# A change to a kernel

A Trainium2 kernel in raw Bass. Each change is traced through the code before it is run; then its result is given, and at the end why.

## The inputs

From the reference program:

~~~python
kernel_name = 'mk_gnn_preln_d2_gnn_r8_91cdb6'
~~~

The reference program's inputs, by name, type and shape:

~~~text
x: float32 [6250, 128]
src: int32 [206250]
dst: int32 [206250]
edge_attr_50: float32 [206250, 50]
edge_type_3: int32 [206250]
node_type_3: int32 [6250]
L0_gnn_emb_table: float32 [3, 128]
L0_gnn_W: float32 [3, 128, 128]
L0_gnn_att_src: float32 [3, 128]
L0_gnn_att_dst: float32 [3, 128]
L0_gnn_bias: float32 [3, 128]
L1_gnn_fW1: float32 [50, 128]
L1_gnn_fb1: float32 [128]
L1_gnn_fW2: float32 [128, 128]
L1_gnn_fb2: float32 [128]
L1_gnn_dW: float32 [128, 128]
L1_gnn_db: float32 [128]
L1_gnn_uW1: float32 [128, 128]
L1_gnn_ub1: float32 [128]
L1_gnn_uW2: float32 [128, 128]
L1_gnn_ub2: float32 [128]
~~~

## The kernel

This version passes the check below. Parts that the changes do not touch are left out, as marked.

~~~python
import numpy as np
import concourse.bass as bass
from concourse import mybir
from contextlib import ExitStack
N, D, NT, RBF = 6250, 128, 3, 50
E = 206250
P = 128
CH = 6
UE = CH * P
SL = 6
NU = -(-E // (UE * SL)) * SL
TURNS = NU // SL
EP = NU * UE
W = 32
KEYS = NT * W
# ... lines 16 to 18 left out
GN = G * P
NP = TILES * P
NW = NP + W
PASSES = NP // W
ROW = 132
TQ = NU // 3
SLOPE = 0.2
EPS = 1e-5
STEP = 2.0 ** 50
# ... lines 28 to 34 left out
class Held:
    def __init__(self, nc, ctx):
        sb = lambda name, shape, dt=fp32: ctx.enter_context(nc.sbuf_tensor(name, shape, dt))
        self.cst = sb("cst", [P, 4 * P + KEYS + 1])
# ... lines 39 to 43 left out
        self.iota = c[:, 4 * P:4 * P + KEYS]
        self.kind = c[:, 4 * P + KEYS:]
        self.rows_w = sb("rows_w", [P, NT, 64])
        self.dst = sb("dst", [P, NU, CH], u16)
        self.key = sb("key", [P, NU, CH], bf16)
        self.ubase = sb("ubase", [P, NU])
        self.base = sb("base", [P, NU])
        self.base_i = sb("base_i", [P, NU], i32)
# ... lines 52 to 55 left out
def constants():
    c = np.zeros((P, 4 * P + KEYS + 1), np.float32)
# ... lines 58 to 61 left out
    c[:, 4 * P:4 * P + KEYS] = np.arange(KEYS)
    c[:, 4 * P + KEYS] = np.arange(P)
# ... lines 64 to 71 left out
def prepare(nc, h, a, acc, state, typ, table):
    with ExitStack() as ctx:
        sb = lambda name, shape, dt=fp32: ctx.enter_context(nc.sbuf_tensor("pr_" + name, shape, dt))
        pb = lambda name, n=1024: ctx.enter_context(nc.psum_tensor("pr_" + name, [P, n], fp32))
        sem = lambda name: ctx.enter_context(nc.semaphore("pr_" + name))
        raw = sb("raw", [P, NU, CH], i32)
        lim, col = sb("lim", [P, 2, NU]), sb("col", [P, 2, 3])
        span, top = sb("span", [P, NU]), sb("top", [P, 1])
        wt, att, emb = sb("wt", [P, NT, D]), sb("att", [P, 2 * NT]), sb("emb", [3, D])
        score = sb("score", [P, 2 * NT])
# ... lines 82 to 86 left out
        (cst_in, dst_in, typ_in, w_in, att_in, emb_in, nt_in) = (sem(k) for k in "cst_in dst_in typ_in w_in att_in emb_in nt_in".split())
        x_in, out_done, rows_free = ([sem(f"{k}{s}") for s in range(2)] for k in ("x_in", "out_done", "rows_free"))
        (s_lims, s_dst, s_turned, s_cols, s_spread, s_steps, s_weights, s_score, s_const, s_filled, s_onehot, s_emb, s_stats, s_var, s_dev,
         s_inv, s_shift, s_relu, s_feat, s_turn, s_xt, s_scores, s_acc, s_as, s_begun, s_blank) = (sem(k) for k in (
             "lims dst turned cols spread steps weights score const filled onehot emb stats var dev inv shift relu feat turn xt scores acc as begun blank").split())
        block = ctx.enter_context(nc.Block())
        @block.sync
        def _(sp):
            def types(g):
                sp.dma_start(nt_i[:, :], a["node_type_3"][0:1, bass.ds(g * GN, GN)].to_broadcast([3, GN])).then_inc(nt_in, 16)
# ... lines 97 to 100 left out
            sp.dma_start(raw[:, :, :], a["dst"][:, :, :]).then_inc(dst_in, 16)
            sp.dma_start(x[:, 1, :, :], a["x"][1, :, :, :]).then_inc(x_in[1], 16)
            sp.dma_start(wt[:, :, :], a["w_t"][:, :, :]).then_inc(w_in, 16)
# ... lines 104 to 108 left out
            sp.wait_ge(s_dst, 2)
            sp.dma_start(raw[:, :, :], a["edge_type_3"][:, :, :]).then_inc(typ_in, 16)
# ... lines 111 to 120 left out
        def _(pool):
            pool.sem_inc(rows_free[0], 1)
            pool.sem_inc(rows_free[1], 1)
            for k, (part, value) in enumerate(((state[0:64, :, NP:NW], 0.0), (acc[:, :, NP:NW], 0.0), (state[64:P, :, :], 1.0))):
# ... lines 125 to 141 left out
        def _(pe):
# ... lines 143 to 152 left out
            def scores(g, first):
# ... lines 154 to 156 left out
                for t in range(G):
                    last = nc.tensor.matmul(ps_s[:, 8 + NT * t:8 + NT * t + NT], xt[:, t * P:(t + 1) * P], score[:, 0:NT], start=True, stop=True)
# ... lines 159 to 161 left out
            pe.wait_ge(w_in, 16)
# ... lines 163 to 173 left out
            last.then_inc(s_turned, 1)
            turn(0, 0)
            embeddings(1)
            pe.wait_ge(s_score, 1)
            scores(0, True)
            pe.wait_ge(s_cols, 2)
            for k in range(2):
                for q in range(3):
                    last = nc.tensor.matmul(ps_l[:, k * 512 + q * TQ:k * 512 + (q + 1) * TQ],
                                            col[0:TQ, k, q:q + 1].to_broadcast([TQ, P]), h.ident[0:TQ, 0:TQ],
# ... lines 184 to 197 left out
        def _(act):
            def finish_group(g, s):
                act.wait_ge(s_xt, g + 1)
                nc.scalar.copy(acc[:, :, bass.ds(g * GN, GN)], xt[:, :].unsqueeze(1).to_broadcast([P, NT, GN])).then_inc(s_acc, 1)
                act.wait_ge(s_scores, g + 1)
                nc.scalar.copy(rows[:, s, :, D:D + NT], ps_s[:, 8:8 + NT * G].rearrange("p (t k) -> p t k", k=NT)).then_inc(s_as, 1)
            def group(g, s, first):
                act.wait_ge(s_var, g + 1)
                nc.scalar.activation(dev[:, :], moments[:, :, 1], ACT.Sqrt, bias=eps[:, :]).then_inc(s_dev, 1)
                act.wait_ge(s_shift, g + 1)
                for t in range(G):
                    last = nc.scalar.activation(relu[:, t, :], x[:, s, t, :], ACT.Relu, bias=shift[:, t:t + 1], scale=inv[:, t:t + 1])
# ... lines 210 to 216 left out
        def _(dve):
            def normalised(g, s, count, first):
# ... lines 219 to 221 left out
                nc.vector.tensor_tensor(rows[:, s, :, 0:D], relu[:, :, :], ps_e[:, 0:GN].rearrange("p (t f) -> p t f", t=G), ALU.add).then_inc(s_feat, 1)
            def turned(g, first):
                dve.wait_ge(s_turn, g + 1)
                if not first:
                    dve.wait_ge(s_acc, g)
                    dve.wait_ge(s_scores, g)
                nc.vector.tensor_copy(xt[:, :], ps_x[:, 0:GN]).then_inc(s_xt, 1)
            def group(g, s, count, before, first=False):
# ... lines 230 to 234 left out
                nc.vector.tensor_scalar(nt1h[:, :], nt_i[:, :], h.kind[0:3, :], None, ALU.is_equal).then_inc(s_onehot, 1)
# ... lines 236 to 247 left out
                nc.vector.scalar_tensor_tensor(out=shift[:, :], in0=moments[:, :, 0], scalar=-1.0, in1=inv[:, :],
                                               op0=ALU.mult, op1=ALU.mult).then_inc(s_shift, 1)
                if before:
                    turned(g - 1, before[-1])
# ... lines 252 to 258 left out
            nc.vector.tensor_reduce(out=lim[:, 0, :], in_=raw[:, :, :], op=ALU.min, axis=AX.X).then_inc(s_dst, 1)
            nc.vector.tensor_reduce(out=lim[:, 1, :], in_=raw[:, :, :], op=ALU.max, axis=AX.X).then_inc(s_lims, 1)
            nc.vector.tensor_copy(h.dst[:, :, :], raw[:, :, :]).then_inc(s_dst, 1)
            dve.wait_ge(s_weights, 1)
            nc.vector.tensor_copy(score[:, :], ps_s[:, 0:2 * NT]).then_inc(s_score, 1)
            dve.wait_ge(s_score, 1)
            dve.wait_ge(s_blank, 1)
            nc.vector.tensor_copy(h.rows_w[:, :, 0], score[:, NT:2 * NT])
            nc.vector.tensor_tensor(h.rows_w[:, :, 32], score[:, 0:NT], score[:, NT:2 * NT], ALU.add)
            group(1, 1, 0, (0, 0, True))
            dve.wait_ge(s_turned, 1)
# ... lines 270 to 273 left out
            nc.vector.tensor_copy(typ[:, :, :], raw[:, :, :])
# ... lines 275 to 280 left out
            nc.vector.tensor_copy(h.ubase[:, :], ps_l[:, 0:NU]).then_inc(s_steps, 1)
            dve.wait_ge(s_steps, 1)
            nc.vector.tensor_tensor(span[:, :], ps_l[:, 512:512 + NU], h.ubase[:, :], ALU.subtract).then_inc(s_steps, 1)
# ... lines 284 to 287 left out
            nc.vector.tensor_scalar(h.wide[:, :], top[:, :], W - 0.5, None, ALU.is_gt).then_inc(s_steps, 1)
            dve.wait_ge(s_steps, 4)
            nc.vector.tensor_scalar(h.narrow[:, :], h.wide[:, :], -1.0, 1.0, ALU.mult, ALU.add)
            nc.vector.tensor_scalar(h.passes[:, :], h.wide[:, :], PASSES - 1.0, 1.0, ALU.mult, ALU.add)
            turned(g, False)
STEPS = 8
def start_pass(nc, dve, h, r, steps, key_ready, begun, rel, typ=None, less_key=None):
    done = [0]
    def link(ins):
        done[0] += 1
        ins.then_inc(steps, 1)
        dve.wait_ge(steps, r * STEPS + done[0])
    link(nc.vector.tensor_tensor(h.base[:, :], h.ubase[:, :], h.narrow[:, :].to_broadcast([P, NU]), ALU.mult))
    link(nc.vector.tensor_tensor(h.base[:, :], h.base[:, :], h.sweep[:, :].to_broadcast([P, NU]), ALU.add))
    nc.vector.tensor_copy(h.base_i[:, :], h.base[:, :])
    link(nc.vector.tensor_tensor(rel, h.dst[:, :, :], h.base[:, :].unsqueeze(2).to_broadcast([P, NU, CH]), ALU.subtract))
    link(nc.vector.scalar_tensor_tensor(out=h.sweep[:, :], in0=h.wide[:, :], scalar=float(W), in1=h.sweep[:, :], op0=ALU.mult, op1=ALU.add))
    link(nc.vector.tensor_scalar(h.key[:, :, :], rel, -0.5, None, ALU.is_gt))
    link(nc.vector.scalar_tensor_tensor(out=h.key[:, :, :], in0=rel, scalar=W - 0.5, in1=h.key[:, :, :], op0=ALU.is_lt, op1=ALU.mult))
    if typ is not None:
        link(nc.vector.scalar_tensor_tensor(out=rel, in0=typ[:, :, :], scalar=float(W), in1=rel, op0=ALU.mult, op1=ALU.add))
    link(nc.vector.scalar_tensor_tensor(out=rel, in0=rel, scalar=1.0, in1=h.key[:, :, :], op0=ALU.add, op1=ALU.mult))
    if typ is None:
        done[0] += 1
        dve.sem_inc(steps, 1)
    assert done[0] == STEPS
    if less_key is not None:
        nc.vector.tensor_scalar(less_key, rel, -1.0, -STEP, ALU.add, ALU.mult).then_inc(key_ready, 1)
    else:
        nc.vector.tensor_scalar(h.key[:, :, :], rel, -1.0, None, ALU.add).then_inc(key_ready, 1)
    dve.wait_ge(key_ready, r + 1)
    dve.sem_inc(begun, 1)
def pass_count(eng, h):
    return eng.value_load(h.passes[0:1, 0:1], min_val=1, max_val=PASSES)
def bases(nc, engine, h, first, count):
    return nc.values_load_multi_w_load_instructions(h.base_i[0:1, bass.ds(first, count)], engines=[engine],
                                                    min_val=0, max_val=N,
                                                    skip_runtime_bounds_check_because="a destination is a node, a padding edge's is N")[1]
# ... lines 326 to 353 left out
def gather_units(pool, h, table, xg, width, idx, idx_in, gathered, xg_free, pool_turn):
    with pool.Fori(0, pass_count(pool, h)) as r:
        with pool.Fori(0, TURNS) as i:
            for s in range(SL):
# ... lines 358 to 360 left out
                pool.sem_inc(pool_turn, 1)
# ... lines 362 to 367 left out
def attention_edges(nc, h, a, acc, state, typ, table, den, project):
    with ExitStack() as ctx:
        sb = lambda name, shape, dt=fp32: ctx.enter_context(nc.sbuf_tensor("ae_" + name, shape, dt))
        pb = lambda name, n=512: ctx.enter_context(nc.psum_tensor("ae_" + name, [P, n], fp32))
        sem = lambda name: ctx.enter_context(nc.semaphore("ae_" + name))
        idx = [sb(f"idx{v}", [P, LOAD * CH], i32) for v in range(LOADS)]
        xg = sb("xg", [P, XS, CH, ROW])
        oh3, pick = sb("oh3", [P, CH, NT], bf16), sb("pick", [P, CH, NT])
        sc = sb("sc", [P, 2, CH])
        less_key = sb("less_key", [P, NU, CH])
        off = sb("off", [P, 2, CH, KEYS], bf16)
        e = sb("e", [P, 3, CH * KEYS])
        by_chunk = [e[:, q, :].rearrange("p (c k) -> p c k", c=CH) for q in range(3)]
        by_half = [e[:, q, :].rearrange("p (h k) -> p h k", h=2) for q in range(3)]
        rel = e[:, :, :].rearrange("p a k -> p (a k)")[:, 0:NU * CH].rearrange("p (u c) -> p u c", c=CH)
        upper = sb("upper", [P, CH * KEYS])
        high, high_k = sb("high", [P, KEYS]), sb("high_k", [KEYS, 1])
        rise = sb("rise", [64, 2, KEYS])
        ps_tz, ps_c, ps_m = pb("ps_tz"), pb("ps_c"), pb("ps_m")
        ps_a = [pb(f"ps_a{b}") for b in range(2)]
        ps_y = pb("ps_y", 1024)
        ps_z = ps_tz[:, P:P + KEYS]
        HALF = CH // 2 * KEYS
        scores = ps_y[:, :].rearrange("p (h k) -> p h k", h=2)[:, :, 0:HALF]
        less_max, rescale = ps_m[:, 0:KEYS], ps_m[:, KEYS:2 * KEYS]
        idx_in = [sem(f"idx_in{v}") for v in range(LOADS)]
# ... lines 394 to 402 stand in the diff
        def kv(ap):
            return ap.rearrange("p (t n) -> p t n", t=NT)
        @block.sync
        def _(sp):
            first_indices(sp, a, idx, idx_in)
            project.load(sp, a)
            load_indices(sp, a, h, idx, idx_in, gathered, landed)
            sp.wait_ge(merged, 1)
            for t in range(NT):
                sp.dma_start(den[:, t, :], state[64:65, t, 0:NP].rearrange("o (p c) -> o p c", p=P)).then_inc(den_out, 16)
            sp.wait_ge(den_out, 16 * NT)
        @block.gpsimd
        def _(pool):
            gather_units(pool, h, table, xg, ROW, idx, idx_in, gathered, xg_free, pool_turn)
        @block.scalar
        def _(act):
            act.sem_inc(row_out, NT)
            with act.Fori(0, GROUPS) as g:
                for t in range(NT):
                    act.wait_ge(row_ps, g * NT + t + 1)
                    for k in range(2):
                        last = nc.scalar.copy(state[0:64, t, bass.ds(g * GN + k * (GN // 2), GN // 2)], row_banks[t][k][0:64, 0:GN // 2])
                    last.then_inc(row_out, 1)
            with act.Fori(0, pass_count(act, h)) as r:
                def exps(n, s):
                    act.wait_ge(s_sub, n)
                    nc.scalar.activation(e[:, s % 3, :], e[:, s % 3, :], ACT.Exp).then_inc(s_e, 1)
                def rescales(n):
                    act.wait_ge(s_less, n)
                    nc.scalar.activation(rescale, rescale, ACT.Exp).then_inc(s_rescale, 1)
                def uppers(n):
                    act.wait_ge(s_masked, n)
                    nc.scalar.activation(upper[:, :].rearrange("p (h k) -> p h k", h=2), scores, ACT.Relu, scale=1.0 - SLOPE).then_inc(s_upper, 1)
                def raw(n, s, fresh):
                    if not fresh:
                        act.wait_ge(s_leaky, n - 1)
                    act.wait_ge(s_dst, n)
                    act.wait_ge(s_score, n)
                    for c in range(CH):
                        last = nc.scalar.activation(scores[:, c // 3, c % 3 * KEYS:(c % 3 + 1) * KEYS], ps_c[:, 0:KEYS], ACT.Identity,
                                                    bias=sc[:, s % 2, c:c + 1])
                    last.then_inc(s_raw, 1)
# ... lines 445 to 452 stand in the diff
                        lag1, lag2 = not (first and s < 1), not (first and s < 2)
                        if lag2:
                            rescales(n - 2)
                        if lag1:
                            uppers(n - 1)
                        if lag2:
                            exps(n - 2, s - 2)
                        elsewhere(s, i * SL + s)
                        raw(n, s, first and s == 0)
                act.wait_ge(key_ready, r + 1)
                turns(act, turn)
                n = (r + 1) * NU
                rescales(n - 1)
                uppers(n)
                exps(n - 1, SL - 2)
                rescales(n)
                exps(n, SL - 1)
        @block.tensor
        def _(pe):
            pe.sem_inc(xg_free, XS)
            with pe.Fori(0, GROUPS) as g:
                for t in range(NT):
                    pe.wait_ge(row_out, g * NT + t + 1)
                    for k in range(2):
                        last = nc.tensor.matmul(row_banks[t][k][0:64, 0:GN // 2], h.rows_w[:, t, :],
                                                acc[:, t, bass.ds(g * GN + k * (GN // 2), GN // 2)], start=True, stop=True)
# ... lines 479 to 482 left out
            with pe.Fori(0, pass_count(pe, h)) as r:
                def sums(n, s, fresh):
                    pe.wait_ge(s_e, n)
                    if not fresh:
                        pe.wait_ge(s_den, n - 2)
                    for c in range(CH):
                        last = nc.tensor.matmul(ps_a[s % 2][:, 0:KEYS], xg[:, s % XS, c, 0:D], by_chunk[s % 3][:, c, :], start=(c == 0), stop=(c == CH - 1))
                    last.then_inc(xg_free, 1)
                def totals(n, s, chunks):
                    for c in chunks:
                        last = nc.tensor.matmul(ps_a[s % 2][64:65, KEYS:2 * KEYS], h.ones[:, 0:1], by_chunk[s % 3][:, c, :], start=(c == 0), stop=(c == CH - 1))
                    if CH - 1 in chunks:
                        last.then_inc(s_sum, 1)
                def turned(n):
                    pe.wait_ge(s_high, n)
                    nc.tensor.transpose(ps_tz[0:KEYS, 0:P], high[:, :], h.ident).then_inc(s_turned, 1)
                def targets(n, base, fresh):
                    if not fresh:
                        pe.wait_ge(s_raw, n - 1)
                    nc.tensor.matmul(kv(ps_c[:, 0:KEYS]), h.ones[0:1, :], state[0:1, :, bass.ds(base, W)], start=True, stop=True).then_inc(s_dst, 1)
                def highest_row(n):
                    pe.wait_ge(s_highk, n)
                    nc.tensor.matmul(ps_z[0:65, 0:KEYS], high_k[:, :].to_broadcast([KEYS, 65]), h.ident[0:KEYS, 0:KEYS],
                                     start=True, stop=True).then_inc(s_z, 1)
                def maxima(n):
                    pe.wait_ge(s_rise, n)
                    nc.tensor.matmul(ps_m[:, 0:2 * KEYS], h.less_row32[0:64, :], rise[:, :, :].rearrange("p a k -> p (a k)"),
                                     start=True, stop=True).then_inc(s_less, 1)
                def turn(i, first):
                    base = bases(nc, mybir.EngineType.PE, h, i * SL, SL)
                    for s in range(SL):
# ... lines 514 to 523 left out
                        targets(n, base[s], first and s == 0)
                        if lag2:
                            sums(n - 2, s - 2, first and s < 4)
                        if lag1:
                            turned(n - 1)
                pe.wait_ge(key_ready, r + 1)
                pe.sem_inc(begun, 1)
                turns(pe, turn)
                n = (r + 1) * NU
                highest_row(n - 1)
                totals(n - 2, SL - 3, range(CH))
                maxima(n - 1)
                sums(n - 1, SL - 2, False)
                turned(n)
                highest_row(n)
                totals(n - 1, SL - 2, range(CH))
                maxima(n)
                sums(n, SL - 1, False)
                totals(n, SL - 1, range(CH))
        @block.vector
        def _(dve):
            nc.vector.memset(rise[:, :, :], 0.0).then_inc(rise_zero, 1)
            with dve.Fori(0, pass_count(dve, h)) as r:
                def types(unit):
                    of = typ[:, bass.ds(unit, 1), :].rearrange("p o c -> p (o c)")
                    nc.vector.tensor_tensor(oh3[:, :, :], of.unsqueeze(2).to_broadcast([P, CH, NT]),
                                            h.iota[:, 0:NT].unsqueeze(1).to_broadcast([P, CH, NT]), ALU.is_equal).then_inc(s_oh, 1)
                def score(n, s, i):
                    dve.wait_ge(gathered[s % XS], GI * (PER * (r * TURNS + i) + s // XS + 1))
                    dve.wait_ge(s_oh, n)
                    nc.vector.tensor_tensor(pick[:, :, :], oh3[:, :, :], xg[:, s % XS, :, D:D + NT], ALU.mult).then_inc(s_pick, 1)
# ... lines 555 to 561 stand in the diff
                def leaky(n, s):
                    dve.wait_ge(s_upper, n)
                    nc.vector.scalar_tensor_tensor(out=by_half[s % 3], in0=scores, scalar=SLOPE, in1=upper[:, :].rearrange("p (h k) -> p h k", h=2),
                                                   op0=ALU.mult, op1=ALU.add).then_inc(s_leaky, 1)
                def highest(n, s):
                    dve.wait_ge(s_leaky, n)
                    nc.vector.tensor_reduce(out=high[:, :], in_=by_chunk[s % 3].rearrange("p c k -> p k c"), op=ALU.max, axis=AX.X).then_inc(s_high, 1)
# ... lines 569 to 585 stand in the diff
                                            ALU.add).then_inc(s_sub, 1)
# ... lines 587 to 604 stand in the diff
                    if weigh:
                        highest_key(n - 2)
                    if look:
# ... lines 608 to 614 stand in the diff
                        subtract(n - 2, s - 2)
                    if merge:
                        add_sums(n - 3, s - 3, base(3))
                    if weigh:
                        scale(n - 2, base(2), fresh and s == 2)
                    if chain:
                        leaky(n - 1, s - 1)
                        highest(n - 1, s - 1)
                def turn(i, first):
                    back = 0 if first else 3
                    base = bases(nc, mybir.EngineType.DVE, h, i * SL - back, SL - 1 + back)
                    for s in range(SL):
                        step((r * TURNS + i) * SL + s + 1, s, i, i * SL + s, lambda k: base[s + back - k],
                             [k for k in range(4) if not first or k <= s], first)
                start_pass(nc, dve, h, r, steps, key_ready, begun, rel, typ, less_key[:, :, :])
                with dve.If(r < 1), dve.Fori(0, GROUPS) as g:
                    dve.wait_ge(row_out, NT * g + 2 * NT)
                    own = state[32:33, :, bass.ds(g * GN, GN)]
                    nc.vector.scalar_tensor_tensor(out=own, in0=own, scalar=SLOPE, in1=own, op0=ALU.mult, op1=ALU.max).then_inc(row_max, 1)
                turns(dve, turn)
# ... lines 635 to 641 stand in the diff
    def __init__(self, nc, ctx):
        sb = lambda name, shape: ctx.enter_context(nc.sbuf_tensor("pj_" + name, shape, fp32))
        self.w, self.dw = sb("w", [P, NT, D]), sb("dw", [P, D])
        self.loaded = ctx.enter_context(nc.semaphore("pj_loaded"))
    def load(self, sp, a):
        sp.dma_start(self.w[:, :, :], a["L0_gnn_W"].rearrange("t i o -> i t o")).then_inc(self.loaded, 16)
        sp.dma_start(self.dw[:, :], a["L1_gnn_dW"][:, :]).then_inc(self.loaded, 16)
class Sources:
    def __init__(self, nc, ctx):
        self.idx = [ctx.enter_context(nc.sbuf_tensor(f"ce_idx{v}", [P, LOAD * CH], i32)) for v in range(LOADS)]
        self.idx_in = [ctx.enter_context(nc.semaphore(f"ce_idx_in{v}")) for v in range(LOADS)]
HALVES = ((0, 4), (4, G))
def finish_attention(nc, h, a, acc, den, rden, table, y, project, sources):
    with ExitStack() as ctx:
        sb = lambda name, shape, dt=fp32: ctx.enter_context(nc.sbuf_tensor("fa_" + name, shape, dt))
        pb = lambda name: ctx.enter_context(nc.psum_tensor("fa_" + name, [P, 1024], fp32))
        sem = lambda name: ctx.enter_context(nc.semaphore("fa_" + name))
        r, bias, total, db = sb("r", [P, NT, NP // P]), sb("bias", [P, NT, D]), sb("total", [P, 2, D]), sb("db", [P, D])
        inv_den, att = sb("inv_den", [P, 2, NT, GN]), sb("att_sum", [P, 2, NT, GN])
        x, relu, hd = sb("x", [P, 3, G, D]), sb("relu", [P, 2, G, D]), sb("hd", [P, 2, G, D])
        stats, moments = sb("stats", [P, G, 6]), sb("moments", [P, G, 2])
        dev, inv, shift, eps = sb("dev", [P, G]), sb("inv", [P, G]), sb("shift", [P, G]), sb("eps", [P, 1])
        ht = sb("ht", [P, GN])
        ps_o, ps_h, ps_m = [pb(f"ps_o{s}") for s in range(2)], pb("ps_h"), pb("ps_m")
        x_in, d_in, stored = ([sem(f"{k}{s}") for s in range(n)] for k, n in (("x_in", 3), ("d_in", 2), ("stored", 2)))
        (s_inverted, rden_out, biases_in, epsilon, s_bias, s_xb, s_att, s_out, s_x1, s_stats, s_var,
         s_dev, s_inv, s_shift, s_relu, s_y, s_turned, s_ht, s_hd, s_hdc) = (sem(k) for k in (
             "inverted rden_out biases_in eps bias xb att out x1 stats var dev inv shift relu y "
             "turned ht hd hdc").split())
        block = ctx.enter_context(nc.Block())
        @block.sync
        def _(sp):
            def load_den(g):
                if g > 1:
                    sp.wait_ge(s_att, g - 1)
                sp.dma_start(inv_den[:, g % 2, :, :], rden[:, g * GN:(g + 1) * GN].rearrange("(o t) n -> o t n", o=1).to_broadcast([P, NT, GN])).then_inc(d_in[g % 2], 16)
# ... lines 678 to 681 left out
            sp.dma_start(bias[:, :, :], a["L0_gnn_bias"].rearrange("(o t) f -> o t f", o=1).to_broadcast([P, NT, D])).then_inc(biases_in, 16)
            sp.dma_start(db[:, :], a["L1_gnn_db"].rearrange("(o f) -> o f", o=1).to_broadcast([P, D])).then_inc(biases_in, 16)
# ... lines 684 to 695 left out
        def _(pool):
            def add_bias(g):
                pool.wait_ge(x_in[g % 3], 16 * (g // 3) + 16)
                nc.gpsimd.tensor_tensor(x[:, g % 3, :, :], x[:, g % 3, :, :], total[:, 1, :].unsqueeze(1).to_broadcast([P, G, D]), ALU.add).then_inc(s_xb, 1)
            def add_relu(g):
                for k in range(2):
                    pool.wait_ge(s_relu, 2 * g + k + 1)
                nc.gpsimd.tensor_tensor(y[:, g, :, :], x[:, g % 3, :, :], relu[:, g % 2, :, :], ALU.add).then_inc(s_y, 1)
# ... lines 704 to 706 left out
            pool.wait_ge(s_bias, 2)
# ... lines 708 to 719 left out
        def _(pe):
# ... lines 721 to 732 left out
            def turn(g):
                for k, (a0, a1) in enumerate(HALVES):
# ... lines 735 to 739 left out
                    last.then_inc(s_turned, 1)
            def messages(g):
                for k, (a0, a1) in enumerate(HALVES):
# ... lines 743 to 745 left out
                    for j in range(a0, a1):
                        last = nc.tensor.matmul(ps_m[:, j * P:(j + 1) * P], ht[:, j * P:(j + 1) * P], project.dw[:, :], start=True, stop=True)
# ... lines 748 to 760 left out
        def _(act):
            act.wait_ge(epsilon, 1)
            for g in range(GROUPS):
                act.wait_ge(s_var, g + 1)
                nc.scalar.activation(dev[:, :], moments[:, :, 1], ACT.Sqrt, bias=eps[:, :]).then_inc(s_dev, 1)
# ... lines 766 to 768 left out
                for a0, a1 in HALVES:
                    for j in range(a0, a1):
                        last = nc.scalar.activation(relu[:, g % 2, j, :], x[:, g % 3, j, :], ACT.Relu, bias=shift[:, j:j + 1], scale=inv[:, j:j + 1])
                    last.then_inc(s_relu, 1)
                for k, (a0, a1) in enumerate(HALVES):
                    act.wait_ge(s_turned, 2 * g + k + 1)
# ... lines 775 to 778 left out
        def _(dve):
            def normalise_sums(g):
# ... lines 781 to 783 left out
                nc.vector.tensor_tensor(att[:, g % 2, :, :], acc[:, :, g * GN:(g + 1) * GN], inv_den[:, g % 2, :, :], ALU.mult).then_inc(s_att, 1)
            def store_messages(g):
# ... lines 786 to 788 left out
                nc.vector.tensor_tensor(hd[:, g % 2, :, :], ps_m[:, 0:GN].rearrange("p (t f) -> p t f", t=G),
                                        db[:, :].unsqueeze(1).to_broadcast([P, G, D]), ALU.add).then_inc(s_hdc, 1)
            def group(g):
# ... lines 792 to 794 left out
                nc.vector.tensor_tensor(xf, xf, ps_o[g % 2][:, 0:GN], ALU.add).then_inc(s_x1, 1)
# ... lines 796 to 806 left out
                nc.vector.scalar_tensor_tensor(out=shift[:, :], in0=moments[:, :, 0], scalar=-1.0, in1=inv[:, :],
                                               op0=ALU.mult, op1=ALU.mult).then_inc(s_shift, 1)
# ... lines 809 to 812 left out
            nc.vector.reciprocal(r[:, :, :], den[:, :, :]).then_inc(s_inverted, 1)
            nc.vector.memset(eps[:, :], EPS).then_inc(epsilon, 1)
            dve.wait_ge(biases_in, 32)
            nc.vector.tensor_tensor(total[:, 0, :], bias[:, 0, :], bias[:, 1, :], ALU.add).then_inc(s_bias, 1)
            dve.wait_ge(s_bias, 1)
            nc.vector.tensor_tensor(total[:, 1, :], total[:, 0, :], bias[:, 2, :], ALU.add).then_inc(s_bias, 1)
            normalise_sums(0)
            normalise_sums(1)
            for g in range(GROUPS):
                group(g)
            store_messages(GROUPS - 1)
def convolution_edges(nc, h, a, acc, update, table, sources):
    with ExitStack() as ctx:
        sb = lambda name, shape, dt=fp32: ctx.enter_context(nc.sbuf_tensor("ce_" + name, shape, dt))
        pb = lambda name, n=1024: ctx.enter_context(nc.psum_tensor("ce_" + name, [P, n], fp32))
        sem = lambda name: ctx.enter_context(nc.semaphore("ce_" + name))
        H = UE // 2
        fw1, fb1, fw2, fb2 = sb("fw1", [RBF, D]), sb("fb1", [D, 1]), sb("fw2", [D, D]), sb("fb2", [P, D])
        xg = sb("xg", [P, XS, CH, D])
        ea = sb("ea", [RBF, LOADS, LOAD * UE])
        hid = sb("hid", [P, 2, UE])
        msg = sb("msg", [P, 3, CH, D])
        hot = sb("hot", [P, 3, CH, W])
        rel = sb("rel", [P, NU, CH])
        ps_h = pb("ps_h")
        ps_f = [pb(f"ps_f{b}") for b in range(2)]
        ps_a = [pb(f"ps_a{b}", 512) for b in range(2)]
# ... lines 840 to 847 stand in the diff
            sp.dma_start(fw1[:, :], a["L1_gnn_fW1"][:, :]).then_inc(w_in, 16)
            sp.dma_start(fb1[:, :], a["L1_gnn_fb1"].rearrange("(f o) -> f o", o=1)).then_inc(w_in, 16)
            sp.dma_start(fw2[:, :], a["L1_gnn_fW2"][:, :]).then_inc(w_in, 16)
            sp.dma_start(fb2[:, :], a["L1_gnn_fb2"].rearrange("(o f) -> o f", o=1).to_broadcast([P, D])).then_inc(w_in, 16)
            update.load(sp, a)
            def attributes(r, i, v):
                sp.wait_ge(s_hid, (r * TURNS + i) * SL + LOAD * (v + 1))
                sp.dma_start(ea[:, v, :],
                             a["edge_attr_50"][:, 0:10, bass.ds((i * LOADS + v) * LOAD * UE, LOAD * UE)]).then_inc(ea_in[v], 16)
            load_indices(sp, a, h, sources.idx, sources.idx_in, gathered, sem_landed, attributes)
        @block.scalar
        def _(act):
            act.wait_ge(w_in, 64)
            with act.Fori(0, pass_count(act, h)) as r:
                def turn(i, first):
                    for s in range(SL):
                        n, b = (r * TURNS + i) * SL + s + 1, s % 2
                        act.wait_ge(s_hid, n + XS)
                        if not (first and s < 2):
                            act.wait_ge(s_flt, n - 2)
                        nc.scalar.activation(hid[:, b, :].rearrange("p (k e) -> p k e", k=2), ps_h[:, :].rearrange("p (k e) -> p k e", k=2)[:, :, 0:H],
                                             ACT.Silu, bias=fb1[:, :]).then_inc(s_act, 1)
                turns(act, turn)
        @block.gpsimd
        def _(pool):
            gather_units(pool, h, table, xg, D, sources.idx, sources.idx_in, gathered, s_msg, pool_turn)
        @block.tensor
        def _(pe):
            pe.sem_inc(s_hid, XS)
            pe.wait_ge(w_in, 64)
            with pe.Fori(0, pass_count(pe, h)) as r:
                def filters(n, s, fresh):
                    b = s % 2
                    pe.wait_ge(s_act, n)
                    if not fresh:
                        pe.wait_ge(s_msg, n - 2 + XS)
                    for c in range(CH):
                        last = nc.tensor.matmul(ps_f[b][:, c * D:(c + 1) * D], hid[:, b, c * P:(c + 1) * P], fw2[:, :], start=True, stop=True)
                    last.then_inc(s_flt, 1)
                def sums(n, s, fresh):
                    if not fresh:
                        pe.wait_ge(s_acc, n - 2)
                    pe.wait_ge(s_msg, n + XS)
                    for c in range(CH):
                        last = nc.tensor.matmul(ps_a[s % 2][:, 0:W], msg[:, s % 3, c, :], hot[:, s % 3, c, :], start=(c == 0), stop=(c == CH - 1))
                    last.then_inc(s_sum, 1)
                def turn(i, first):
                    for s in range(SL):
                        n = (r * TURNS + i) * SL + s + 1
                        if not (first and s < 1):
                            pe.wait_ge(s_act, n - 1)
                        if s % LOAD == 0:
                            pe.wait_ge(ea_in[s // LOAD], 16 * (r * TURNS + i + 1))
                        for k in range(2):
                            q = (2 * (s % LOAD) + k) * H
                            last = nc.tensor.matmul(ps_h[:, k * 512:k * 512 + H], fw1[:, :], ea[:, s // LOAD, q:q + H], start=True, stop=True)
                        last.then_inc(s_hid, 1)
                        if not (first and s < 1):
                            filters(n - 1, (s - 1) % SL, first and s < 3)
                        if not (first and s < 3):
                            sums(n - 3, (s - 3) % SL, first and s < 5)
                turns(pe, turn)
                n = (r + 1) * NU
                filters(n, SL - 1, False)
                for s in range(3):
                    sums(n - 2 + s, SL - 3 + s, False)
        @block.vector
        def _(dve):
            dve.sem_inc(s_msg, XS)
            nc.vector.memset(h.sweep[:, :], 0.0).then_inc(cleared, 1)
            nc.vector.memset(acc[:, :], 0.0).then_inc(cleared, 1)
            dve.wait_ge(cleared, 2)
            dve.wait_ge(w_in, 64)
            with dve.Fori(0, pass_count(dve, h)) as r:
# ... lines 922 to 928 stand in the diff
                    nc.vector.tensor_tensor(filt, filt, fb2[:, :].unsqueeze(1).to_broadcast([P, CH, D]), ALU.add).then_inc(s_bias, 1)
                    dve.wait_ge(s_bias, n)
                    dve.wait_ge(gathered[s % XS], GI * count)
                    nc.vector.tensor_tensor(msg[:, s % 3, :, :], filt, xg[:, s % XS, :, :], ALU.mult).then_inc(s_msg, 1)
                def merge(n, s, base, fresh):
                    dve.wait_ge(s_sum, n)
                    if not fresh:
                        dve.wait_ge(s_acc, n - 1)
                    win = bass.ds(base, W)
                    nc.vector.tensor_tensor(acc[:, win], acc[:, win], ps_a[s % 2][:, 0:W], ALU.add).then_inc(s_acc, 1)
                def turn(i, first):
                    back = 0 if first else 4
                    base = bases(nc, mybir.EngineType.DVE, h, i * SL - back, SL - 4 + back)
                    for s in range(SL):
                        t = r * TURNS + i
                        n, v = t * SL + s + 1, (s - 1) % SL
                        if not (first and s < 4):
                            merge(n - 4, (s - 4) % SL, base[s + back - 4], first and s == 4)
                        if not (first and s < 1):
                            one_hot(i * SL + s - 1, v)
                            messages(n - 1, v, PER * t + v // XS + 1 - (PER if s == 0 else 0))
                start_pass(nc, dve, h, r, steps, key_ready, begun, rel[:, :, :])
                turns(dve, turn)
                n = (r + 1) * NU
                base = bases(nc, mybir.EngineType.DVE, h, NU - 4, 4)
                merge(n - 3, SL - 4, base[0], False)
                one_hot(NU - 1, SL - 1)
                messages(n, SL - 1, PER * TURNS * (r + 1))
                for s in range(1, 4):
                    merge(n - 3 + s, SL - 4 + s, base[s], False)
                dve.wait_ge(s_acc, n)
class Update:
    def __init__(self, nc, ctx):
        sb = lambda name, shape: ctx.enter_context(nc.sbuf_tensor("up_" + name, shape, fp32))
        self.w1, self.b1, self.w2, self.b2 = sb("w1", [D, D]), sb("b1", [D, 1]), sb("w2", [D, D]), sb("b2", [P, D])
        self.loaded = ctx.enter_context(nc.semaphore("up_loaded"))
    def load(self, sp, a):
# ... lines 966 to 968 left out
        sp.dma_start(self.b2[:, :], a["L1_gnn_ub2"].rearrange("(o f) -> o f", o=1).to_broadcast([P, D])).then_inc(self.loaded, 16)
def finish(nc, h, acc, update, y, out):
    with ExitStack() as ctx:
        sb = lambda name, shape, dt=fp32: ctx.enter_context(nc.sbuf_tensor("fi_" + name, shape, dt))
        pb = lambda name: ctx.enter_context(nc.psum_tensor("fi_" + name, [P, 1024], fp32))
        sem = lambda name: ctx.enter_context(nc.semaphore("fi_" + name))
        hid = sb("hid", [P, 2, GN])
        ps_u, ps_y = [pb(f"ps_u{s}") for s in range(2)], [pb(f"ps_y{s}") for s in range(2)]
        (out_done, s_u, s_hid, s_v, s_bias, s_y) = (sem(k) for k in "out_done u hid v bias y".split())
# ... lines 978 to 987 left out
        def _(pe):
            def first_product(g, s):
                for k in range(2):
                    last = nc.tensor.matmul(ps_u[s][:, k * 512:k * 512 + half], update.w1[:, :],
                                            acc[:, bass.ds(g * GN + k * half, half)], start=True, stop=True)
                last.then_inc(s_u, 1)
            def second_product(g, s, fresh):
                pe.wait_ge(s_hid, g + 1)
                if not fresh:
                    pe.wait_ge(s_y, g - 1)
                for j in range(G):
                    last = nc.tensor.matmul(ps_y[s][:, j * P:(j + 1) * P], hid[:, s, j * P:(j + 1) * P], update.w2[:, :], start=True, stop=True)
# ... lines 1000 to 1011 left out
        def _(act):
            act.wait_ge(update.loaded, 64)
            def hidden(g, s, fresh):
                act.wait_ge(s_u, g + 1)
                if not fresh:
                    act.wait_ge(s_v, g - 1)
                nc.scalar.activation(hid[:, s, :].rearrange("p (k n) -> p k n", k=2), ps_u[s][:, :].rearrange("p (k n) -> p k n", k=2)[:, :, 0:half],
                                     ACT.Silu, bias=update.b1[:, :]).then_inc(s_hid, 1)
# ... lines 1020 to 1026 left out
        def _(dve):
            dve.wait_ge(update.loaded, 64)
            def add_bias(g):
                of = y[:, bass.ds(g, 1), :, :].rearrange("p o t f -> p (o t) f")
                nc.vector.tensor_tensor(of, of, update.b2[:, :].unsqueeze(1).to_broadcast([P, G, D]), ALU.add).then_inc(s_bias, 1)
            def add_update(g, s):
                dve.wait_ge(s_v, g + 1)
                dve.wait_ge(s_bias, g + 1)
                of = y[:, bass.ds(g, 1), :, :].rearrange("p o t f -> p (o t f)")
                nc.vector.tensor_tensor(of, of, ps_y[s][:, 0:GN], ALU.add).then_inc(s_y, 1)
# ... lines 1037 to 1042 left out
def program(nc, a, out):
# ... lines 1044 to 1046 left out
    with ExitStack() as ctx:
        h = Held(nc, ctx)
        sums = ctx.enter_context(nc.sbuf_tensor("sums", [P, NT, NW], fp32))
        den = ctx.enter_context(nc.sbuf_tensor("den", [P, NT, NP // P], fp32))
        project, sources = Project(nc, ctx), Sources(nc, ctx)
        with nc.sbuf_tensor("state", [P, NT, NW], fp32) as state, nc.sbuf_tensor("typ", [P, NU, CH], bf16) as typ:
            prepare(nc, h, a, sums, state, typ, table0)
            attention_edges(nc, h, a, sums, state, typ, table0, den, project)
        y = ctx.enter_context(nc.sbuf_tensor("y", [P, GROUPS, G, D], fp32))
        finish_attention(nc, h, a, sums, den, rden, table1, y, project, sources)
# ... lines 1057 to 1060 left out
def kernel(**inputs):
# ... lines 1062 to 1065 left out
    def by_unit(v, fill):
        return padded(np.asarray(v), EP, fill).reshape(NU, CH, P).transpose(0, 2, 1)
# ... lines 1068 to 1074 left out
    src = by_unit(given["src"], 0).reshape(NU // LOAD, LOAD, P, CH).transpose(0, 2, 1, 3)
    arrays["src"] = np.pad(src.reshape(NU // LOAD, 2, P // 2, LOAD * CH), ((0, 0), (0, 0), (0, 1), (0, 0)))
    arrays["dst"] = by_unit(given["dst"], N).transpose(1, 0, 2)
# ... lines 1078 to 1089 left out
~~~

## The check

Each version is built for the chip and then run in the instruction-level simulator with its race detector on. The run must end, and the outputs must be finite and agree with the reference within bounds. A version can fail by a data race, a semaphore race, a deadlock, NaN or inf, wrong values, a read of memory that it has not written, or a refusal by the build. The simulator fills memory that was never written with NaN and refuses most reads of bytes that still belong to an earlier tile.

## Change 1, to the kernel above

~~~diff
--- before.py
+++ after.py
@@ -394,9 +394,9 @@
         gathered = [sem(f"gathered{s}") for s in range(XS)]
         landed, xg_free, pool_turn, steps, key_ready, begun, rise_zero = (
             sem(k) for k in "landed xg_free pool_turn steps key_ready begun rise_zero".split())
-        (s_oh, s_pick, s_score, s_off, s_dst, s_raw, s_masked, s_upper, s_leaky, s_high, s_turned, s_highk, s_z, s_new, s_rise, s_max,
-         s_less, s_rescale, s_sub, s_e, s_sum, s_scaled, s_dscaled, s_acc, s_den) = (sem("s_" + k) for k in (
-             "oh pick score off dst raw masked upper leaky high turned highk z new rise max less rescale sub e sum scaled dscaled acc den").split())
+        (s_oh, s_pick, s_score, s_dst, s_raw, s_masked, s_upper, s_leaky, s_high, s_turned, s_highk, s_z, s_new, s_rise,
+         s_less, s_rescale, s_sub, s_e, s_sum, s_den) = (sem("s_" + k) for k in (
+             "oh pick score dst raw masked upper leaky high turned highk z new rise less rescale sub e sum den").split())
         row_ps, row_out, row_max, merged, den_out = (sem(k) for k in "row_ps row_out row_max merged den_out".split())
         row_banks = (ps_a[0][:, :], ps_a[1][:, :]), (ps_y[:, 0:512], ps_y[:, 512:1024]), (ps_c[:, :], ps_m[:, :])
         block = ctx.enter_context(nc.Block())
@@ -445,8 +445,7 @@
                 def elsewhere(s, unit):
                     keys = less_key[:, bass.ds(unit, 1), :].rearrange("p o c -> p (o c)")
                     for c in range(CH):
-                        last = nc.scalar.activation(off[:, s % 2, c, :], h.iota, ACT.Square, bias=keys[:, c:c + 1], scale=STEP)
-                    last.then_inc(s_off, 1)
+                        nc.scalar.activation(off[:, s % 2, c, :], h.iota, ACT.Square, bias=keys[:, c:c + 1], scale=STEP)
                 def turn(i, first):
                     for s in range(SL):
                         n = (r * TURNS + i) * SL + s + 1
@@ -555,7 +554,6 @@
                     dve.wait_ge(s_pick, n)
                     nc.vector.tensor_reduce(out=sc[:, s % 2, :], in_=pick[:, :, :], op=ALU.add, axis=AX.X).then_inc(s_score, 1)
                 def mask(n, s):
-                    dve.wait_ge(s_off, n)
                     dve.wait_ge(s_raw, n)
                     nc.vector.scalar_tensor_tensor(out=scores, in0=off[:, s % 2, :, :].rearrange("p (h c) k -> p h (c k)", h=2), scalar=-1.0,
                                                    in1=scores, op0=ALU.mult, op1=ALU.add).then_inc(s_masked, 1)
@@ -569,17 +567,15 @@
                 def highest_key(n):
                     dve.wait_ge(s_turned, n)
                     nc.vector.tensor_reduce(out=high_k[:, :], in_=ps_tz[0:KEYS, 0:P], op=ALU.max, axis=AX.X).then_inc(s_highk, 1)
-                def raise_max(n, base, fresh):
+                def raise_max(n, base):
                     m = state[32:33, :, bass.ds(base, W)]
                     new, fall = rise[32:33, 0, :], rise[32:33, 1, :]
-                    if not fresh:
-                        dve.wait_ge(s_max, n - 1)
                     dve.wait_ge(s_z, n)
                     nc.vector.tensor_tensor(kv(new), kv(ps_z[32:33, 0:KEYS]), m, ALU.max).then_inc(s_new, 1)
                     dve.wait_ge(s_new, n)
                     nc.vector.tensor_tensor(kv(fall), kv(new), m, ALU.subtract).then_inc(s_rise, 1)
                     dve.wait_ge(s_rise, n)
-                    nc.vector.tensor_tensor(m, m, kv(new), ALU.max).then_inc(s_max, 1)
+                    nc.vector.tensor_tensor(m, m, kv(new), ALU.max)
                 def subtract(n, s):
                     dve.wait_ge(s_rescale, n)
                     nc.vector.tensor_tensor(by_chunk[s % 3], by_chunk[s % 3], less_max.unsqueeze(1).to_broadcast([P, CH, KEYS]),
@@ -587,18 +583,14 @@
                 def scale(n, base, fresh):
                     win = bass.ds(base, W)
                     if not fresh:
-                        dve.wait_ge(s_acc, n - 1)
-                    nc.vector.tensor_tensor(acc[:, :, win], acc[:, :, win], kv(rescale), ALU.mult).then_inc(s_scaled, 1)
-                    if not fresh:
                         dve.wait_ge(s_den, n - 1)
-                    nc.vector.tensor_tensor(state[64:65, :, win], state[64:65, :, win], kv(ps_m[64:65, KEYS:2 * KEYS]), ALU.mult).then_inc(s_dscaled, 1)
+                    nc.vector.tensor_tensor(acc[:, :, win], acc[:, :, win], kv(rescale), ALU.mult)
+                    nc.vector.tensor_tensor(state[64:65, :, win], state[64:65, :, win], kv(ps_m[64:65, KEYS:2 * KEYS]), ALU.mult)
                 def add_sums(n, s, base):
                     b = s % 2
                     win = bass.ds(base, W)
-                    dve.wait_ge(s_scaled, n)
                     dve.wait_ge(s_sum, n)
-                    nc.vector.tensor_tensor(acc[:, :, win], acc[:, :, win], kv(ps_a[b][:, 0:KEYS]), ALU.add).then_inc(s_acc, 1)
-                    dve.wait_ge(s_dscaled, n)
+                    nc.vector.tensor_tensor(acc[:, :, win], acc[:, :, win], kv(ps_a[b][:, 0:KEYS]), ALU.add)
                     nc.vector.tensor_tensor(state[64:65, :, win], state[64:65, :, win], kv(ps_a[b][64:65, KEYS:2 * KEYS]), ALU.add).then_inc(s_den, 1)
                 def step(n, s, i, unit, base, stages, fresh):
                     look, chain, weigh, merge = (k in stages for k in range(4))
@@ -608,7 +600,7 @@
                         types(unit)
                         score(n, s, i)
                     if weigh:
-                        raise_max(n - 2, base(2), fresh and s == 2)
+                        raise_max(n - 2, base(2))
                     if chain:
                         mask(n - 1, s - 1)
                     if weigh:
@@ -635,7 +627,6 @@
                 base = bases(nc, mybir.EngineType.DVE, h, NU - 3, 3)
                 for s in range(3):
                     step((r + 1) * NU + s + 1, s, None, None, lambda k: base[s + 3 - k], range(s + 1, 4), False)
-                dve.wait_ge(s_acc, (r + 1) * NU)
                 dve.wait_ge(s_den, (r + 1) * NU)
             dve.sem_inc(merged, 1)
 class Project:
@@ -840,8 +831,8 @@
         sem_landed = sem("landed")
         gathered = [sem(f"gathered{s}") for s in range(XS)]
         ea_in = [sem(f"ea_in{v}") for v in range(LOADS)]
-        (w_in, pool_turn, steps, key_ready, begun, cleared, s_hid, s_act, s_flt, s_bias, s_hot, s_msg, s_sum, s_acc) = (
-            sem("c_" + k) for k in "w_in pool_turn steps key_ready begun cleared hid act flt bias hot msg sum acc".split())
+        (w_in, pool_turn, steps, key_ready, begun, cleared, s_hid, s_act, s_flt, s_bias, s_msg, s_sum, s_acc) = (
+            sem("c_" + k) for k in "w_in pool_turn steps key_ready begun cleared hid act flt bias msg sum acc".split())
         block = ctx.enter_context(nc.Block())
         @block.sync
         def _(sp):
@@ -922,7 +913,7 @@
                 def one_hot(unit, s):
                     keys = h.key[:, bass.ds(unit, 1), :].rearrange("p o c -> p (o c)")
                     nc.vector.tensor_tensor(hot[:, s % 3, :, :], h.iota[:, 0:W].unsqueeze(1).to_broadcast([P, CH, W]),
-                                            keys.unsqueeze(2).to_broadcast([P, CH, W]), ALU.is_equal).then_inc(s_hot, 1)
+                                            keys.unsqueeze(2).to_broadcast([P, CH, W]), ALU.is_equal)
                 def messages(n, s, count):
                     filt = ps_f[s % 2][:, 0:CH * D].rearrange("p (c f) -> p c f", c=CH)
                     dve.wait_ge(s_flt, n)
~~~

### Trace

1. Hunks in order.
- Semaphore list: `s_off`, `s_max`, `s_scaled`, `s_dscaled` and `s_acc` go from `attention_edges`.
- `elsewhere`: the ACT writes of `off[:, s % 2]` lose their increment, and `mask` loses `dve.wait_ge(s_off, n)`.
- `raise_max`: loses the `s_max` wait, its increment and the `fresh` argument. Buffers are `state[32:33]` and `rise`.
- `scale`: now waits once on `s_den` n-1. Its two products on `acc` and `state[64:65]` carry no increment.
- `add_sums`: waits only on `s_sum`, and only its second add increments (`s_den`).
- `step`: the call of `raise_max` is adapted. The tail of the pass drops the `s_acc` wait.
- `convolution_edges`: `s_hot` goes, and `one_hot` no longer increments.

2. Names. Do printed lines still use a dropped name? In `attention_edges`, PE's `sums` waits on `s_den`, `maxima` on `s_rise` and `leaky` on `s_upper`; no dropped name remains. In `convolution_edges`, `s_acc` is still declared and `s_hot` has no printed wait. Lines 479-482 and 514-523 are left out, so nothing is claimed of them.

3. `off`. ACT issues `elsewhere(s, ...)` and then `raw(n, s, ...)`, whose last activation increments `s_raw`. `mask` waits `dve.wait_ge(s_raw, n)`. Does that cover the six Square writes? The Trainium skill's PSUM page says the ScalarE queue is strict FIFO and that an engine-attached increment fires at completion. Six activations of `elsewhere` and six of `raw` precede or carry increment n. The overwrite two units later (n=3 into slot 0) follows `uppers(2)`, which waits for `s_masked` 2 and so for mask 1. Both directions are closed by `last.then_inc(s_raw, 1)` and `act.wait_ge(s_masked, n)`.

4. `one_hot`. `hot[:, s % 3]` is written by DVE before `messages` of the same unit. That ends with the product incrementing `s_msg`, and PE's `sums` waits for `s_msg` n+XS. The increment is on a later instruction of the same FIFO queue, so `hot` is written by then. For reuse, unit 4 overwrites unit 1's slot after `merge(1)`, which waited for `s_sum` 1: at step n=5 the order is `merge(n - 4)` and then `one_hot` for unit 4. Nothing is open here.

5. The order inside `step(n)`, with the diff's lines put in place, is: `highest_key(n-2)`, types and `score(n)`, `raise_max(n-2)`, `mask(n-1)`, `subtract(n-2)`, `add_sums(n-3)`, `scale(n-2)`, `leaky(n-1)`, `highest(n-1)`. `highest` begins with `dve.wait_ge(s_leaky, n)`, satisfied by the DVE instruction just before it. That self-wait holds the queue until `leaky`, and with it everything earlier on DVE, has completed.

6. `raise_max`. Its third instruction writes `state[32:33]` at a window, and the next unit's first instruction reads a window that may overlap. First trips: `raise_max(1)` in step 3, then `highest(2)` waits for `s_leaky` 2, then `raise_max(2)` in step 4. A middle unit is the same. Tail with N=(r+1)*NU: `raise_max(N-1)` is in step N+1 (stages 1, 2, 3), which contains `leaky(N)` and `highest(N)`; `raise_max(N)` comes in step N+2. Ordered. Inside one call the waits on `s_new` and `s_rise` remain. Between passes the final `s_den` wait and the links of `start_pass` stand in between.

7. `scale(n)` after `add_sums(n-1)`. `add_sums(n-1)` issues the `acc` add and then the den add with `s_den`. `scale` waits for `s_den` n-1 before both products, so the FIFO covers the `acc` add. With `fresh` (n=1 of a pass) no add of that pass has run, and an earlier pass ended with `dve.wait_ge(s_den, (r + 1) * NU)`. Closed.

8. `add_sums(n)` after `scale(n)`: a read after write on `acc[:, :, win]` and on `state[64:65, :, win]`. Formerly `s_scaled` and `s_dscaled` ordered it. First trip: `scale(1)` in step 3, `leaky(2)`, `highest(2)` with its wait, then `add_sums(1)` in step 4. Ordered by `s_leaky` 2. A middle unit n has `leaky(n+1)` and the wait of `highest(n+1)` between. The same holds for N-1, whose `scale` lies in step N+1 with `leaky(N)`.

9. Last unit. The tail runs `for s in range(3)` with stages `range(s + 1, 4)`. For s=1 the stages are {2, 3}: `highest_key(N)`, `raise_max(N)`, `subtract(N)`, `add_sums(N-1)`, `scale(N)`; `chain` is false, so there is no `leaky` and no `highest`. For s=2 the stage is {3}: only `add_sums(N)`. The windows are `base(2)` = `base[1+3-2]` = `base[2]` for `scale(N)` and `base(3)` = `base[2+3-3]` = `base[2]` for `add_sums(N)`, the same 32 columns.

10. Does anything between prove that the products of `scale(N)` completed? They carry no increment at all. The `s_den` N-1 wait lies before them. The only wait after them is `dve.wait_ge(s_sum, n)` with n=N. `s_sum` N comes from PE's `totals(N)`, after `sums(N)`, which waits for `s_e` N and `s_den` N-2. `s_e` N follows ACT's `exps(N)`, which waits for `s_sub` N, set by `subtract(N)`, and that is issued before `scale(N)`. The chain therefore leads back to a point ahead of the products, and `s_sum` N may already stand when they issue.

11. Does DVE's own order suffice? The Trainium skill's VectorE page says the DRAIN does not make a same-engine read after write safe, and lists a semaphore, one intervening DVE op or strict ordering as removing the stale read. Here the sequence is acc product, state product, acc add, state add: each pair has one other op between. The measured staleness may thus not show in values, but that is an observation and no semaphore orders the pair. A detector that goes by semaphores has two unordered accesses to `acc`, and two to `state[64:65]`. The kernel's `link` in `start_pass` waits even between consecutive DVE instructions.

12. Remaining places. `sums(n)` overwrites `ps_a[s % 2]` after `s_den` n-2, which is incremented by the later of the two reading adds. After the loop, the wait for `s_den` N covers the last `acc` add by FIFO, and `merged` follows it. No counts change, so no new deadlock.

13. Weighing. All dropped waits except one pair are replaced by `s_leaky`, `s_den`, `s_raw` or `s_msg`. The pair left open is `scale(N)` to `add_sums(N)` at the end of every pass, met on every run as a missing order. The forecast is a data race in `acc`, or equally in the den row, unless the detector accepts DVE's own order for such a pair. Values would probably be right.

Verdict before the run: it fails with a data race (chance of passing: 30 in 100).

### Result

The version failed with a data race.

~~~text
RaceCondition: Single-core race (core 0)
READ(sums) without proper synchronization with prior op WRITE(sums) which is DVE instruction #4217, but this READ is only synchronized with DVE instructions through #4216.
Prior Instruction I-2740 : DVE TensorTensor out=[dt.float32@sums_set:R[DVE_tmp_2743][[18912, 128], [6304, 3], [1, 32]]] in=[dt.float32@sums_set:R[DVE_tmp_2743][[18912, 128], [6304, 3], [1, 32]], dt.float32@ae_ps_m_set+96:[[512, 128], [1, 96]]] op=AluOpType.mult 
Current Instruction I-2753 : DVE TensorTensor wait:S[ae_s_sum]>=R[DVE_tmp_2666] out=[dt.float32@sums_set:R[DVE_tmp_2743][[18912, 128], [6304, 3], [1, 32]]] in=[dt.float32@sums_set:R[DVE_tmp_2743][[18912, 128], [6304, 3], [1, 32]], dt.float32@ae_ps_a1_set:[[512, 128], [1, 96]]] op=AluOpType.add 
~~~

## Trying a fix

Steps 9 to 11 found it: I-2740 (#4217) is the `acc` product of `scale(N)`, I-2753 the add of `add_sums(N)`; #4216 is the last den add covered by `s_den`. One semaphore on `scale`'s later product, awaited in `add_sums`, orders both pairs, `acc` and den row.

~~~diff
--- before.py
+++ after.py
@@ -396,6 +396,6 @@
             sem(k) for k in "landed xg_free pool_turn steps key_ready begun rise_zero".split())
         (s_oh, s_pick, s_score, s_dst, s_raw, s_masked, s_upper, s_leaky, s_high, s_turned, s_highk, s_z, s_new, s_rise,
-         s_less, s_rescale, s_sub, s_e, s_sum, s_den) = (sem("s_" + k) for k in (
-             "oh pick score dst raw masked upper leaky high turned highk z new rise less rescale sub e sum den").split())
+         s_less, s_rescale, s_sub, s_e, s_sum, s_scaled, s_den) = (sem("s_" + k) for k in (
+             "oh pick score dst raw masked upper leaky high turned highk z new rise less rescale sub e sum scaled den").split())
         row_ps, row_out, row_max, merged, den_out = (sem(k) for k in "row_ps row_out row_max merged den_out".split())
         row_banks = (ps_a[0][:, :], ps_a[1][:, :]), (ps_y[:, 0:512], ps_y[:, 512:1024]), (ps_c[:, :], ps_m[:, :])
@@ -586,8 +586,9 @@
                         dve.wait_ge(s_den, n - 1)
                     nc.vector.tensor_tensor(acc[:, :, win], acc[:, :, win], kv(rescale), ALU.mult)
-                    nc.vector.tensor_tensor(state[64:65, :, win], state[64:65, :, win], kv(ps_m[64:65, KEYS:2 * KEYS]), ALU.mult)
+                    nc.vector.tensor_tensor(state[64:65, :, win], state[64:65, :, win], kv(ps_m[64:65, KEYS:2 * KEYS]), ALU.mult).then_inc(s_scaled, 1)
                 def add_sums(n, s, base):
                     b = s % 2
                     win = bass.ds(base, W)
+                    dve.wait_ge(s_scaled, n)
                     dve.wait_ge(s_sum, n)
                     nc.vector.tensor_tensor(acc[:, :, win], acc[:, :, win], kv(ps_a[b][:, 0:KEYS]), ALU.add)
~~~

The den product comes after the `acc` product in DVE's queue, so its increment covers both before either add. Each unit is scaled once, before its add, so `s_scaled` reaches n across passes and the wait cannot deadlock. One semaphore returns out of five dropped in this block. The remaining risk is another dropped order hidden behind the first message, such as `hot`, where step 4 relies on a later increment of the same queue; it looks sound. Chance of passing: 91 in 100.

The patched version passed the check.

The run shows that the check finds no missing order beyond those that the `s_scaled` wait restores; the patched version was not run on a chip. The patch cures the fault. It gives up a small part of the change: `s_scaled` returns, incremented and awaited for every unit, although only the last unit of a pass needs it, since `s_leaky` already orders the others. No run tested the den pair alone.

## Why change 1 failed

The rule that decides the case: on DVE a same-engine read needs proven completion of the write, and for the check queue order alone is no proof. The message reports that the proof is missing: the read is synchronized only through #4216, and the write is #4217. Before the change, the waits on `s_scaled` and `s_dscaled` gave that proof for every unit, the last of a pass included.

On a chip, the Trainium skill's VectorE page measured one intervening DVE op as removing the stale read. Each pair here has one, so likely only the checker objects; not run on a chip.

The trace in hindsight. Steps 9 and 10 decided it, and they hold. The result settles step 11's doubt, and the "unless" of step 13: the checker does not accept DVE's own order for this read after write, even with another op between. The den pair of step 11 is not in the message; it was likely a second fault, and in the patched version the one `s_scaled` wait orders it too. Steps 9 and 10 rest on printed lines alone; `turns`, which sets the `first` behind step 7's `fresh`, is left out. The failing version gave no values, so step 13's guess that they would be right stays untested.

To carry over. When a completion wait is dropped because a later stage of a software pipeline waits anyway, run the drain steps with their reduced stages and check that the stand-in wait still falls between the write and the read.
